# A change to a kernel

A Trainium2 kernel in Tile for eight cores. Each change is traced through the code before it is run; then its result is given, and at the end why.

## The inputs

From the reference program:

~~~python
kernel_name = 'mk_prb_d1_jaxref_r4_2cd30c'
def setup_float32(seed: int=0):
    np.random.seed(seed)
    _w = jnp.asarray
    def _L0_attn_setup():
        import jax, jax.numpy as jnp
        import numpy as np
        NUM_HEADS = 16
        HIDDEN = 256
        HEAD_DIM = HIDDEN // NUM_HEADS
        B, L = (1, 512)
        key = jax.random.key(0)
        ks = jax.random.split(key, 5)
        scale = 1.0 / np.sqrt(HIDDEN)
        x = jax.random.normal(ks[0], (B, L, HIDDEN), dtype=jnp.float32)
        Wq = jax.random.normal(ks[1], (HIDDEN, HIDDEN), dtype=jnp.float32) * scale
        Wk = jax.random.normal(ks[2], (HIDDEN, HIDDEN), dtype=jnp.float32) * scale
        Wv = jax.random.normal(ks[3], (HIDDEN, HIDDEN), dtype=jnp.float32) * scale
        Wo = jax.random.normal(ks[4], (HIDDEN, HIDDEN), dtype=jnp.float32) * scale
        return {'x': x, 'Wq': Wq, 'Wk': Wk, 'Wv': Wv, 'Wo': Wo}
    _L0_attn_in = _L0_attn_setup()
    def _L0_ffn_setup():
        import jax, jax.numpy as jnp
        import numpy as np
        B, S, H, I, E, TOP_K = (1, 512, 256, 512, 8, 2)
        key = jax.random.key(0)
        ks = jax.random.split(key, 6)
        x = jax.random.normal(ks[0], (B, S, H), dtype=jnp.float32)
        Wr = jax.random.normal(ks[1], (H, E), dtype=jnp.float32) * (1.0 / np.sqrt(H))
        br = jnp.zeros((E,), dtype=jnp.float32)
        W1 = jax.random.normal(ks[2], (E, H, I), dtype=jnp.float32) * (1.0 / np.sqrt(H))
        W3 = jax.random.normal(ks[3], (E, H, I), dtype=jnp.float32) * (1.0 / np.sqrt(H))
        W2 = jax.random.normal(ks[4], (E, I, H), dtype=jnp.float32) * (1.0 / np.sqrt(I))
        return {'x': x, 'Wr': Wr, 'br': br, 'W1': W1, 'W3': W3, 'W2': W2}
    _L0_ffn_in = _L0_ffn_setup()
    _d = {'L0_attn_x': _L0_attn_in['x'], 'L0_attn_Wq': _L0_attn_in['Wq'], 'L0_attn_Wk': _L0_attn_in['Wk'], 'L0_attn_Wv': _L0_attn_in['Wv'], 'L0_attn_Wo': _L0_attn_in['Wo'], 'L0_ffn_Wr': _L0_ffn_in['Wr'], 'L0_ffn_br': _L0_ffn_in['br'], 'L0_ffn_W1': _L0_ffn_in['W1'], 'L0_ffn_W3': _L0_ffn_in['W3'], 'L0_ffn_W2': _L0_ffn_in['W2']}
    _x0 = _d['L0_attn_x']
    _d['L0_attn_x'] = jax.random.normal(jax.random.fold_in(jax.random.key(0), 1), (8, 1024, 256), dtype=_x0.dtype)
    del _x0
    return _d
def setup_inputs():
    return {k: jnp.asarray(v).astype(jnp.bfloat16) for k, v in setup_float32(0).items()}
~~~

## The kernel

This version passes the check below. Parts that the changes do not touch are left out, as marked.

~~~python
from contextlib import ExitStack
from concourse import bass, mybir
from concourse.libnrt import (
    TRN2_NUM_CORES_PER_NODE,
    PhysicalAddress,
    get_dma_mask_from_physical,
    logical_to_physical_core_id,
)
from concourse.kernels.custom_comms.operand import DstId, remote_transfer
BF = mybir.dt.bfloat16
F32 = mybir.dt.float32
I32 = mybir.dt.int32
U32 = mybir.dt.uint32
ALU = mybir.AluOpType
ACT = mybir.ActivationFunctionType
AX = mybir.AxisListType
PSUM = bass.MemoryType.PSUM
P = 128
NT = 8
H = 256
NH = 16
NE = 8
CAP = 320
STEPS = ((3, 128), (6, 256), (NT, CAP))
EARLY = 256
NB = 20
PARTS = (tuple((j, 0, P) for j in range(3)), tuple((j, 0, P) for j in range(3, 6)),
         tuple((j, i, i + 64) for j in (6, 7) for i in (0, 64)))
C = 64
NODE = TRN2_NUM_CORES_PER_NODE
ENGINES = 16
def input_shard_spec():
    return {"L0_attn_x": (("core_a", "core_b", "hbm"), None, None)}
def targets(node_id_4):
    phys_of = [logical_to_physical_core_id(lg, node_id_4, trn_type="TRN2") for lg in range(NODE)]
    out = {}
    for lg, ps in enumerate(phys_of):
        pd = phys_of[lg - lg % 8]
        out[ps] = (lg % 8, pd, get_dma_mask_from_physical(ps, pd))
    return out
def bc1(ap, n):
    return ap.unsqueeze(1).to_broadcast([ap.shape[0], n, ap.shape[1]])
def bc2(ap, n):
    return ap.unsqueeze(2).to_broadcast([ap.shape[0], ap.shape[1], n])
class Kernel:
    def __init__(self, tc, ins, out):
        self.tc, self.nc, self.ins, self.out = tc, tc.nc, ins, out
    def iota(self, name, dtype, pattern, base, mul=0):
        n = 1
        for _, k in pattern:
            n *= k
        t = self.cst.tile([P, n], dtype, name=name)
        self.nc.gpsimd.iota(t[:], pattern=pattern, base=base, channel_multiplier=mul,
                            allow_small_or_imprecise_dtypes=True)
        return t
    def load(self):
        nc, ins, big = self.nc, self.ins, self.big
        self.x = big.tile([P, NT, H], BF, name="x")
        xv = ins["L0_attn_x"][0, :, :].rearrange("(t p) h -> p t h", p=P)
        nc.scalar.preload_act_table_set("natural_log_exp_and_others")
        nc.sync.dma_start(out=self.x[:, 0:4, :], in_=xv[:, 0:4, :])
        nc.scalar.dma_start(out=self.x[:, 4:8, :], in_=xv[:, 4:8, :])
        self.wr = big.tile([P, 2, NE], BF, name="wr")
        nc.sync.dma_start(out=self.wr[:], in_=ins["L0_ffn_Wr"][:, :].rearrange("(c p) e -> p c e", p=P))
        self.br = big.tile([P, NE], BF, name="br")
        nc.sync.dma_start(out=self.br[:], in_=ins["L0_ffn_br"][:].partition_broadcast(P))
        self.wraw = []
        self.w1, self.w3, self.w2 = [], [], []
        self.wa = big.tile([P, 5, 6, 512], BF, name="wa", tag="wa")
        self.wb = big.tile([P, 3, 6, 512], BF, name="wb")
        for n in ("Wq", "Wk", "Wv", "Wo"):
            t = big.tile([P, 2, H], BF, name=f"raw{n}")
            if n == "Wv":
                self.load_pair(0)
            nc.sync.dma_start(out=t[:], in_=ins["L0_attn_" + n][:, :].rearrange("(c p) i -> p c i", p=P))
            self.wraw.append(t)
    def load_pair(self, pr, after=None):
        nc, tc, ins = self.nc, self.tc, self.ins
        for e in (2 * pr, 2 * pr + 1):
            w = self.wa[:, e] if e < 5 else self.wb[:, e - 5]
            a, b, c = w[:, 0:2], w[:, 2:4], w[:, 4:6].rearrange("p a (b h) -> p (a b) h", h=H)
            for t, n in ((a, "W1"), (b, "W3"), (c, "W2")):
                i = nc.sync.dma_start(out=t, in_=ins["L0_ffn_" + n][e].rearrange("(c p) i -> p c i", p=P))
                if after is not None:
                    tc.add_manual_dep(i.ins, after.ins.name, mybir.DependencyInfo(
                        mybir.DependencyClass.Sync, mybir.DependencyReason.DATA), reason="leave the DMA queues free")
            self.w1.append(a)
            self.w3.append(b)
            self.w2.append(c)
    def constants(self):
        nc, cst = self.nc, self.cst
        V, G = nc.vector, nc.gpsimd
        self.eps = cst.tile([P, 1], F32, name="eps")
        V.memset(self.eps[:], 1e-5)
        self.ident = cst.tile([P, P], BF, name="ident")
        V.memset(self.ident[:], 1.0)
        G.affine_select(out=self.ident[:], in_=self.ident[:], pattern=[[1, P]], compare_op=ALU.is_equal,
                        fill=0.0, base=0, channel_multiplier=-1)
        self.ones = cst.tile([P, P], BF, name="ones")
        V.memset(self.ones[:], 1.0)
        self.before = cst.tile([P, P], BF, name="before")
# ... lines 102 to 105 left out
        self.sign = cst.tile([P, 8], F32, name="sign")
        V.memset(self.sign[:], 1.0)
        V.memset(self.sign[:].rearrange("p (k a) -> p k a", a=2)[:, :, 1], -1.0)
        self.base = cst.tile([1, 10, 8], BF, name="base")
        self.base1 = cst.tile([1, 10, 8], BF, name="base1")
# ... lines 111 to 118 left out
        self.iota_r = cst.tile([P, P], BF, name="iota_r")
        iota_i = self.iota("iota_i", F32, [[1, P]], 0)
        V.tensor_scalar(out=self.iota_r[:], in0=iota_i[:], scalar1=-63.5, scalar2=None, op0=ALU.add)
# ... lines 122 to 124 left out
        self.mask = cst.tile([P, C], BF, name="mask")
# ... lines 126 to 129 left out
        self.bd = cst.tile([P, 8, 17], BF, name="bd")
# ... lines 131 to 135 left out
        pi = cst.tile([P, 1], I32, name="pi")
        G.iota(pi[:], pattern=[[0, 1]], base=0, channel_multiplier=1)
        par = cst.tile([P, 1], I32, name="par")
        V.tensor_scalar(out=par[:], in0=pi[:], scalar1=16, scalar2=None, op0=ALU.bitwise_and)
        self.parity = cst.tile([P, 2], F32, name="parity")
        V.tensor_scalar(out=self.parity[:, 0:1], in0=par[:], scalar1=0.0, scalar2=None, op0=ALU.is_equal)
        V.tensor_scalar(out=self.parity[:, 1:2], in0=par[:], scalar1=0.0, scalar2=None, op0=ALU.not_equal)
    def bank(self, shape, dtype, name, tag="a"):
        return self.ps.tile(shape, dtype, name=name, tag=tag, bufs={"a": 3, "py": 2, "at": 2, "kv": 1}[tag])
    def keep_warm(self, n, after=()):
        t = self.bank([P, 2, P], F32, "idle", "kv")
        with ExitStack() as st:
            for i in after:
                st.enter_context(self.tc.issue_after(i.ins))
            for _ in range(n):
                i = self.nc.tensor.matmul(t[:], lhsT=self.ones[:], rhs=bc1(self.ones[:], 2), start=True, stop=True)
        return i
    def route(self):
        nc, big, sm = self.nc, self.big, self.sm
        V, x = nc.vector, self.x
        st = sm.tile([P, NT, 6], F32, name="st")
        mv = self.mv = sm.tile([P, NT, 2], F32, name="mv")
        self.keep_warm(10)
        xT = big.tile([P, 2, 2, 512], BF, name="xT", tag="xT_o")
# ... lines 160 to 167 left out
        for kc in range(2):
# ... lines 169 to 178 left out
        sd = sm.tile([P, NT], F32, name="sd")
        rstd = self.rstd = sm.tile([P, NT], F32, name="rstd")
        ln = sm.tile([P, NT], F32, name="ln")
# ... lines 182 to 185 left out
        cs = sm.tile([P, 8], F32, name="cs")
        V.tensor_copy(cs[:], lp[:, 8, :])
        t0 = sm.tile([P, 8, 8], F32, name="t0")
        t1 = sm.tile([P, 8, 8], F32, name="t1")
        V.tensor_tensor(out=t0[:], in0=bc2(mv[:, :, 0], 8), in1=bc1(cs[:], 8), op=ALU.mult)
        V.tensor_tensor(out=t1[:], in0=bc2(sd[:], 8), in1=bc1(self.br[:], 8), op=ALU.mult)
        V.tensor_tensor(out=t0[:], in0=t0[:], in1=t1[:], op=ALU.subtract)
        L = sm.tile([P, 8, 8], F32, name="L")
        V.tensor_tensor(out=L[:], in0=lp[:, 0:8, :], in1=t0[:], op=ALU.subtract)
        top = sm.tile([P, 8, 8], F32, name="top")
        idx = sm.tile([P, 8, 8], U32, name="idx")
# ... lines 197 to 200 left out
        oh = sm.tile([P, 2, 8, 8], F32, name="oh")
        V.tensor_tensor(out=oh[:], in0=idx[:, :, 0:2].rearrange("p t c -> p c t").unsqueeze(3).to_broadcast([P, 2, 8, 8]),
                        in1=self.iota8[:].unsqueeze(1).unsqueeze(1).to_broadcast([P, 2, 8, 8]), op=ALU.is_equal)
        M = sm.tile([P, 10, 8], BF, name="M")
        V.memset(M[:, 8:10, :], 0.0)
        V.tensor_tensor(out=M[:, 0:8], in0=oh[:, 0], in1=oh[:, 1], op=ALU.add)
# ... lines 207 to 221 left out
        ohs = sm.tile([P, 2, 8, 8], F32, name="ohs")
        V.tensor_tensor(out=ohs[:], in0=oh[:], in1=self.sign[:].unsqueeze(1).unsqueeze(1).to_broadcast([P, 2, 8, 8]),
                        op=ALU.mult)
        odd = sm.tile([P, 2, 8], U32, name="odd")
        V.tensor_scalar(out=odd[:], in0=idx2, scalar1=1, scalar2=None, op0=ALU.bitwise_and)
        sg = sm.tile([P, 16], F32, name="sgn")
        V.tensor_scalar(out=sg[:], in0=odd[:].rearrange("p c t -> p (c t)"), scalar1=-2.0, scalar2=1.0, op0=ALU.mult,
                        op1=ALU.add)
        lim = sm.tile([P, 16], F32, name="lim")
        V.scalar_tensor_tensor(out=lim[:].rearrange("p (c t) -> p c t", c=2), in0=idx2, scalar=float(CAP),
                               in1=sg[:].rearrange("p (c t) -> p c t", c=2), op0=ALU.mult, op1=ALU.mult)
        V.scalar_tensor_tensor(out=lim[:], in0=odd[:].rearrange("p c t -> p (c t)"), scalar=-192.0, in1=lim[:],
                               op0=ALU.mult, op1=ALU.add)
        sel = sm.tile([P, 2, 8, 8], F32, name="sel")
        V.tensor_tensor(out=sel[:], in0=pos[:, 0:8, :].unsqueeze(1).to_broadcast([P, 2, 8, 8]), in1=ohs[:], op=ALU.mult)
        slot = sm.tile([P, 16], F32, name="slot")
        V.tensor_reduce(out=slot[:], in_=sel[:].rearrange("p c t e -> p (c t) e"), op=ALU.add, axis=AX.X)
        bq = sm.tile([P, 16], F32, name="bq")
        V.tensor_scalar(out=bq[:], in0=slot[:], scalar1=1.5 * 2 ** 30, scalar2=-1.5 * 2 ** 30, op0=ALU.add, op1=ALU.add)
        rf = sm.tile([P, 16], F32, name="rf")
        V.tensor_tensor(out=rf[:], in0=slot[:], in1=bq[:], op=ALU.subtract)
        ohR = sm.tile([P, 16, P], BF, name="ohR")
        ohB = sm.tile([P, 16, NB], BF, name="ohB")
        rv = sm.tile([P, 3, 16, NB], BF, name="rv")
        def rows(k):
            (nc.gpsimd if k >= 11 else V).tensor_scalar(out=ohR[:, k, :], in0=self.iota_r[:], scalar1=rf[:, k:k + 1],
                                                        scalar2=None, op0=ALU.is_equal)
        for k in range(11, 16):
            rows(k)
        dslot = sm.tile([P, 16], F32, name="dslot")
        V.tensor_tensor(out=dslot[:], in0=slot[:], in1=sg[:], op=ALU.mult)
        rows(0)
        over = sm.tile([P, 16], F32, name="over")
        V.scalar_tensor_tensor(out=over[:], in0=dslot[:], scalar=-256.0, in1=lim[:], op0=ALU.add, op1=ALU.is_gt)
        rows(1)
        bb = sm.tile([P, 16], BF, name="bb")
        V.scalar_tensor_tensor(out=bb[:], in0=over[:], scalar=8192.0, in1=bq[:], op0=ALU.mult, op1=ALU.add)
        rows(2)
        V.tensor_tensor(out=ohB[:], in0=self.iota_b[:].rearrange("p (k b) -> p k b", b=NB), in1=bc2(bb[:], NB),
                        op=ALU.is_equal)
        rows(3)
        V.tensor_scalar(out=rv[:, 0], in0=ohB[:], scalar1=self.p1[:], scalar2=None, op0=ALU.mult)
        V.tensor_tensor(out=rv[:, 1], in0=ohB[:], in1=self.ct[:].rearrange("p (k b) -> p k b", b=NB), op=ALU.mult)
        for k in range(4, 11):
            rows(k)
        tab = self.bank([P, NB], F32, "tab", "py")
        order = [0, 1, 2, 3, 11, 4, 12, 5, 13, 6, 14, 7, 8, 15, 9, 10]
        for k in order:
            for i in range(2):
                self.tabbed = nc.tensor.matmul(tab[:], lhsT=ohR[:, k, :], rhs=rv[:, i, k], start=k + i == 0,
                                               stop=k == 10 and i == 1)
        self.dsti = sm.tile([P, NB], I32, name="dsti")
        V.tensor_scalar(out=self.dsti[:], in0=tab[:], scalar1=-1.0, scalar2=None, op0=ALU.add)
        self.srci = sm.tile([P, NB], I32, name="srci")
        self.routed = V.tensor_scalar(out=self.srci[:], in0=self.dsti[:], scalar1=1023, scalar2=None, op0=ALU.bitwise_and)
        with self.tc.issue_after(self.routed.ins):
            nbx = sm.tile([P, 3, 8], F32, name="nbx")
# ... lines 279 to 282 left out
        with self.tc.issue_after(self.routed.ins):
            w = self.w = sm.tile([P, 2, 8], F32, name="w")
            dm = sm.tile([P, 8], F32, name="dm")
            V.tensor_sub(dm[:], top[:, :, 1], top[:, :, 0])
            V.tensor_tensor(out=dm[:], in0=dm[:], in1=rstd[:], op=ALU.mult)
            self.exps = [nc.scalar.activation(dm[:], dm[:], ACT.Exp)]
            V.tensor_scalar(out=w[:, 0, :], in0=dm[:], scalar1=1.0, scalar2=None, op0=ALU.add)
            V.reciprocal(w[:, 0, :], w[:, 0, :])
            V.tensor_tensor(out=w[:, 1, :], in0=dm[:], in1=w[:, 0, :], op=ALU.mult)
            V.tensor_tensor(out=rv[:, 2], in0=ohB[:], in1=bc2(w[:].rearrange("p c t -> p (c t)"), NB), op=ALU.mult)
            tab = self.bank([P, NB], F32, "tabw", "py")
            for k in range(16):
                i = nc.tensor.matmul(tab[:], lhsT=ohR[:, k, :], rhs=rv[:, 2, k], start=k == 0, stop=k == 15)
            self.keep_warm(8, [i])
            self.gw = sm.tile([P, NB], F32, name="gw")
            nc.scalar.copy(self.gw[:], tab[:])
    def count(self):
        nc, sm, V = self.nc, self.sm, self.nc.vector
        nbx, dslot, lim = self.ranks
        with self.tc.issue_after(self.first.ins):
            for i, (_, n) in enumerate(STEPS):
                V.scalar_tensor_tensor(out=nbx[:, i], in0=nbx[:, i], scalar=float(n), in1=nbx[:, i], op0=ALU.is_gt,
                                       op1=ALU.mult)
            for i in range(2):
                V.tensor_tensor(out=nbx[:, 2], in0=nbx[:, i], in1=nbx[:, 2], op=ALU.max)
            blocks = sm.tile([P, 8], I32, name="blocks")
            V.tensor_scalar(out=blocks[:], in0=nbx[:, 2], scalar1=-1.0, scalar2=0.0, op0=ALU.add, op1=ALU.max)
            V.tensor_scalar(out=blocks[:], in0=blocks[:], scalar1=7, scalar2=None, op0=ALU.logical_shift_right)
            extra = sm.tile([1, 1], I32, name="extra")
            with nc.allow_low_precision(reason="small integers"):
                V.tensor_reduce(out=extra[:], in_=blocks[0:1], op=ALU.add, axis=AX.X)
            rank = sm.tile([P, 16], F32, name="rank")
            V.tensor_tensor(out=rank[:], in0=dslot[:], in1=lim[:], op=ALU.subtract)
            V.tensor_scalar(out=rank[:], in0=rank[:], scalar1=63.5, scalar2=None, op0=ALU.add)
            self.extra = nc.values_load(extra[0:1, 0:1], min_val=0, max_val=56)
        self.rank, self.blocks = rank, blocks
    def xnorm(self):
        nc, big, sm = self.nc, self.big, self.sm
        self.xn = big.tile([P, NT, H], BF, name="xn", tag="xn_kt")
        self.xn_d = nc.dram_tensor("xn_d", [1024, H], BF)
        xv = self.xn_d[:, :].rearrange("(t p) h -> p t h", p=P)
        mr = sm.tile([P, NT], F32, name="mr")
        nc.vector.scalar_tensor_tensor(out=mr[:], in0=self.mv[:, :, 0], scalar=-1.0, in1=self.rstd[:], op0=ALU.mult,
                                       op1=ALU.mult)
        for j in range(NT):
            if j < 4:
                self.rooted = nc.scalar.activation(self.xn[:, j, :], self.x[:, j, :], ACT.Identity, bias=mr[:, j:j + 1],
                                                   scale=self.rstd[:, j:j + 1])
            else:
                with self.tc.issue_after(self.found.ins):
                    (nc.gpsimd if j < 6 else nc.vector).tensor_scalar(
                        out=self.xn[:, j, :], in0=self.x[:, j, :], scalar1=self.mv[:, j, 0:1],
                        scalar2=self.rstd[:, j:j + 1], op0=ALU.subtract, op1=ALU.mult)
            if j % 4 == 3:
                written = nc.sync.dma_start(out=xv[:, j - 3:j + 1], in_=self.xn[:, j - 3:j + 1, :])
        with self.tc.issue_after(written.ins):
            self.load_pair(1)
    def turn_weights(self, i):
        nc = self.nc
        t = self.bank([P, 2, 2, H], BF, "pw", "at")
        for u in range(2):
            for ic in range(2):
                for oc in range(2):
                    nc.tensor.transpose(t[:, u, ic, oc * P:(oc + 1) * P],
                                        self.wraw[i + u][:, oc, ic * P:(ic + 1) * P], self.ident[:])
        return t
    def weights(self, i, t=None):
        nc = self.nc
        t = t or self.turn_weights(i)
        s = self.big.tile([P, 2, 2, H], BF, name=f"wT{i}")
        with self.tc.issue_after(self.rooted.ins):
            nc.scalar.copy(s[:], t[:])
        return [s[:, 0], s[:, 1]]
    def project_qk(self):
        nc, big, wk, tc = self.nc, self.big, self.wk, self.tc
        wT = self.weights(0, self.wT)
        xnT = self.xnT = big.tile([P, 2, 1024], BF, name="xnT", tag="xnT")
        for n in range(2):
            t = self.bank([P, 2, 512], BF, "ptr")
            with ExitStack() as st:
                if n:
                    st.enter_context(tc.issue_after(self.ranked.ins))
                for kc in range(2):
                    for j in range(4):
                        nc.tensor.transpose(t[:, kc, :].rearrange("p (J c i q) -> p J c i q", J=2, c=2, i=2)[:, j // 2, :, j % 2],
                                            self.xn[:, 4 * n + j, kc * P:(kc + 1) * P], self.ident[:])
            nc.scalar.copy(xnT[:, :, 512 * n:512 * n + 512], t[:])
        self.qk = [big.tile([P, 2, 1024], BF, name=f"qk{i}") for i in range(2)]
        for n in range(2):
            for i in range(2):
                for mc in range(2):
                    t = self.bank([P, 512], F32, "pq", "at" if mc else "a")
                    with tc.issue_after((self.tabbed if n else self.ranked).ins):
                        for kc in range(2):
                            nc.tensor.matmul(t[:], lhsT=wT[i][:, kc, mc * P:(mc + 1) * P],
                                             rhs=xnT[:, kc, n * 512:(n + 1) * 512], start=kc == 0, stop=kc == 1)
                    e = wk.tile([P, 512], BF, name="eq", bufs=4)
                    self.exps.append(nc.scalar.activation(e[:], t[:], ACT.Exp))
                    dst = self.qk[i][:, mc, n * 512:(n + 1) * 512]
                    if n == 0:
                        r = wk.tile([P, 512], BF, name="rq", bufs=2)
                        nc.scalar.activation(r[:], t[:], ACT.Relu)
                    with tc.issue_after(self.routed.ins):
                        nc.vector.tensor_scalar(out=e[:], in0=e[:], scalar1=1.0, scalar2=None, op0=ALU.min)
                        if n == 0:
                            nc.vector.tensor_tensor(out=dst, in0=e[:], in1=r[:], op=ALU.add)
                        else:
                            nc.vector.scalar_tensor_tensor(out=dst, in0=t[:], scalar=1.0, in1=e[:], op0=ALU.add,
                                                           op1=ALU.max)
    @staticmethod
    def tile_of(ap, J, c):
        return ap[:, (2 * J + c) * P:(2 * J + c + 1) * P]
    @staticmethod
    def chunk(n):
        return n - n % 4 + n % 4 // 2 + 2 * (n % 2)
    def project_v(self):
        nc, big = self.nc, self.big
        wv, self.wo = self.weights(2)
        flat = big.tile([P, 4 * NH * 2 * 17], F32, name="v")
        nc.gpsimd.memset(flat[:], 0.0)
        v = self.v = flat[:].bitcast(BF).rearrange("p (J c h i d) -> p J c h i d", J=4, c=2, h=NH, i=2)
        for i in range(2):
            nc.gpsimd.memset(v[C * i:C * i + C, :, :, :, i, 16:17], 1.0)
        for J in range(4):
            t = self.bank([P, 2, NH, 16], F32, "pv", "at")
            for c in range(2):
                for kc in range(2):
                    nc.tensor.matmul(t[:, c], lhsT=self.tile_of(self.xnT[:, kc], J, c), rhs=wv[:, kc, :],
                                     start=kc == 0, stop=kc == 1)
            for i in range(2):
                nc.scalar.copy(v[C * i:C * i + C, J, :, :, i, 0:16], t[C * i:C * i + C])
        self.qm = big.tile([P, 2, 16, 2, C], BF, name="qm")
        self.kt = big.tile([P, NT, H], BF, name="kt", tag="xn_kt")
        for n in range(2):
            for mc in range(2):
                for a in range(2):
                    nc.vector.tensor_scalar(out=self.qm[:, mc, 8 * n:8 * n + 8, a, :],
                                            in0=self.qk[0][:, mc, 512 * n:512 * n + 512].rearrange("p (t q) -> p t q", q=C),
                                            scalar1=self.parity[:, a:a + 1], scalar2=None, op0=ALU.mult)
            t = self.bank([P, 4, H], BF, "pk", "at")
            for u in range(4):
                for mc in range(2):
                    nc.tensor.transpose(t[:, u, mc * P:(mc + 1) * P], self.tile_of(self.qk[1][:, mc], 2 * n + u // 2, u % 2),
                                        self.ident[:])
            nc.scalar.copy(self.kt[:, 4 * n:4 * n + 4, :], t[:])
    def gather(self, sb):
        nc = self.nc
        g = self.wk.tile([P, H], BF, name="xg", bufs=12)
        nc.gpsimd.indirect_dma_start(out=g[:], out_offset=None, in_=self.xn_d[:, :],
                                     in_offset=bass.IndirectOffsetOnAxis(ap=self.srci[:, sb:sb + 1], axis=0))
        return g
    def scatter(self, t, sb):
        nc, tc = self.nc, self.tc
        y = self.wk.tile([P, H], BF, name="y", bufs=6)
        nc.scalar.activation(y[:], t[:], ACT.Copy, scale=self.gw[:, sb:sb + 1])
        i = nc.gpsimd.indirect_dma_start(out=self.y_d[:, :], out_offset=bass.IndirectOffsetOnAxis(
            ap=self.dsti[:, sb:sb + 1], axis=0), in_=y[:], in_offset=None, bounds_check=2047, oob_is_err=False)
        for o in self.scatters + self.read:
            tc.declare_no_dep(i.ins, o.ins, reason="disjoint rows")
        self.scatters.append(i)
    def silu(self, out, g):
        with ExitStack() as st:
            for i in self.exps:
                st.enter_context(self.tc.issue_after(i.ins))
            i = self.nc.scalar.activation(out, g, ACT.Silu)
        if self.first_act is None:
            self.first_act = i
    def start_experts(self):
        self.y_d = self.nc.dram_tensor("y_d", [2048, H], BF)
        self.scatters, self.read = [], []
        self.h, self.columns = {}, []
        self.first_act = None
    @staticmethod
    def places(u):
        p = 5 * (u % 4)
        return ((p, p + 4), (p + 1, p + 3), (p + 2,))[u // 4]
    def tokens(self, u):
        nc, wk = self.nc, self.wk
        xT = wk.tile([P, 2, EARLY], BF, name="xgT", bufs=6)
        first = u == 0
        blocks = self.places(u)
        for k, sb in enumerate(blocks):
            xg = self.gather(sb)
            t = self.bank([P, 2, P], BF, "px", "py")
            for kc in range(2):
                i = nc.tensor.transpose(t[:, kc, :], xg[:, kc * P:(kc + 1) * P], self.ident[:])
            dst = xT[:, :, k * P:(k + 1) * P]
            if k % 2 == 0 and not first:
                nc.scalar.copy(dst, t[:])
            else:
                j = nc.vector.tensor_copy(dst, t[:])
                if first:
                    self.first, self.first_pe = j, i
                if first and not k:
                    self.load_pair(2, j)
                    self.load_pair(3, j)
        self.columns.append(xT)
        self.asked = u + 1
    def down(self, parts, sb):
        nc = self.nc
        t = self.bank([P, H], F32, "py", "py")
        n = P // len(parts)
        for ic in range(4):
            for u, (h, e) in enumerate(parts):
                nc.tensor.matmul(t[n * u:n * u + n, :], lhsT=h[:, ic], rhs=self.w2[e][:, ic, :], start=ic == 0,
                                 stop=ic == 3, skip_group_check=True)
        self.scatter(t, sb)
    def unit(self, u):
        nc, wk = self.nc, self.wk
        xT = self.columns.pop(0)
        hT = wk.tile([P, 4, EARLY], BF, name="hT", bufs=4)
        pair = [2 * (u % 4) + i for i in range(2)]
        if u < 8:
            for ic in range(4):
                t = self.bank([P, 2, 2, P], F32, "pg")
                for gu, w in enumerate((self.w1, self.w3)):
                    for i, e in enumerate(pair):
                        for kc in range(2):
                            nc.tensor.matmul(t[:, gu, i], lhsT=w[e][:, kc, ic * P:(ic + 1) * P],
                                             rhs=xT[:, kc, i * P:(i + 1) * P], start=kc == 0, stop=kc == 1)
                s = wk.tile([P, EARLY], BF, name="sg", bufs=4)
                self.silu(s[:], t[:, 0].rearrange("p i s -> p (i s)"))
                nc.vector.tensor_tensor(out=hT[:, ic, :], in0=t[:, 1].rearrange("p i s -> p (i s)"), in1=s[:], op=ALU.mult)
        else:
            for i, e in enumerate(pair):
                t = self.bank([P, 2, 4, 64], F32, "pg")
                for gu, w in enumerate((self.w1[e], self.w3[e])):
                    for ic in range(4):
                        for kc in range(2):
                            nc.tensor.matmul(t[:, gu, ic], lhsT=w[:, kc, ic * P:(ic + 1) * P],
                                             rhs=xT[:, kc, 64 * i:64 * i + 64], start=kc == 0, stop=kc == 1)
                s = wk.tile([P, EARLY], BF, name="sg", bufs=4)
                self.silu(s[:], t[:, 0].rearrange("p i s -> p (i s)"))
                nc.vector.tensor_tensor(out=hT[:, :, 64 * i:64 * i + 64], in0=t[:, 1],
                                        in1=s[:].rearrange("p (i s) -> p i s", i=4), op=ALU.mult)
        self.next_tokens()
        if u:
            self.down_unit(u - 1)
        self.h[u] = hT
    def next_tokens(self):
        if self.asked < 12:
            self.tokens(self.asked)
    def down_unit(self, u):
        h, e = self.h[u], 2 * (u % 4)
        blocks = self.places(u)
        if u < 8:
            for i, sb in enumerate(blocks):
                self.down([(h[:, :, i * P:(i + 1) * P], e + i)], sb)
        else:
            self.down([(h[:, :, 64 * i:64 * i + 64], e + i) for i in range(2)], blocks[0])
    def overflow(self):
        nc, tc, big = self.nc, self.tc, self.big
        V = nc.vector
        n = self.extra
        with tc.If(n > 0):
            w13 = big.tile([P, 2, 2, 512], BF, name="w13x", tag="xn_kt")
            rest = big.tile([P, 4, 512], BF, name="rest", tag="xnT")
            small = big.tile([P, 1152], BF, name="small", tag="small")
# ... lines 541 to 629 left out
    def states(self):
        nc, ps = self.nc, self.ps
        kv = ps.tile([P, 2, 8, 17], F32, name="kv", tag="kv", bufs=1)
        self.state = self.big.tile([P, 15, 2, 8, 17], BF, name="state")
        for n in range(15):
            J, i, c = n // 4, n // 2 % 2, n % 2
            for mc in range(2):
                nc.tensor.matmul(kv[:, mc], lhsT=self.kt[:, 2 * J + c, mc * P:(mc + 1) * P],
                                 rhs=self.v[:, J, c, 8 * mc:8 * mc + 8, i, :], start=n == 0 and mc == 0,
                                 stop=True, skip_group_check=True)
            nc.vector.tensor_tensor(out=self.state[:, n], in0=kv[:],
                                    in1=self.bd[:].unsqueeze(1).to_broadcast([P, 2, 8, 17]), op=ALU.mult)
    def scores(self, J):
        nc, V = self.nc, self.nc.vector
        k = self.qk[1]
        mask = self.mask[:].unsqueeze(1).to_broadcast([P, 8, C])
        ss = self.wk.tile([P, 2, 2, 2, 2, 2, C], BF, name="ss", bufs=2)
        for rp in range(2):
            sc = [self.bank([P, 2, 2, 2, C], F32, "sc", "at") for _ in range(2)]
            for c in range(2):
                for mc in range(2):
                    for i in range(2):
                        for r in range(2):
                            b = 32 * (2 * rp + r)
                            n = self.chunk(4 * J + 2 * i + c)
                            nc.tensor.matmul(sc[r][C * i:C * i + C, c, mc], lhsT=k[b:b + 32, mc, n * C:(n + 1) * C],
                                             rhs=self.qm[b:b + 32, mc, n], start=True, stop=True)
            for r in range(2):
                dst = ss[:, rp, r].rearrange("p c m a q -> p (c m a) q")
                nc.scalar.copy(dst, sc[r][:].rearrange("p c m a q -> p (c m a) q"))
                V.tensor_tensor(out=dst, in0=dst, in1=mask, op=ALU.mult)
        return ss
    def attend(self, J):
        nc, V, wk, q = self.nc, self.nc.vector, self.wk, self.qk[0]
        ss = self.scores(J)
        an = wk.tile([P, 2, NH, 16], BF, name="an", bufs=2)
        for mc in range(2):
            o = self.bank([P, 2, 8, 17], F32, "pa", "at")
            for i in range(2):
                for c in range(2):
                    n = 4 * J + 2 * i + c
                    if n:
                        nc.tensor.matmul(o[C * c:C * c + C, i], lhsT=q[:, mc, self.chunk(n) * C:(self.chunk(n) + 1) * C],
                                         rhs=self.state[:, n - 1, mc], start=i == 0 or n == 2, stop=True, skip_group_check=True)
            for h in range(8):
                for c in range(2):
                    nc.tensor.matmul(o[C * c:C * c + C, :, h, :], lhsT=ss[:, h // 4, h // 2 % 2, c, mc, h % 2],
                                     rhs=self.v[:, J, c, 8 * mc + h], start=False, stop=True,
                                     skip_group_check=True)
            rec = wk.tile([P, 2, 8], F32, name="rec", bufs=3)
            V.tensor_scalar(out=rec[:], in0=o[:, :, :, 16], scalar1=1e-6, scalar2=None, op0=ALU.max)
            V.reciprocal(rec[:], rec[:])
            V.tensor_tensor(out=an[:, :, 8 * mc:8 * mc + 8], in0=o[:, :, :, 0:16],
                            in1=rec[:].unsqueeze(3).to_broadcast([P, 2, 8, 16]), op=ALU.mult)
        sums = []
        for i in range(2):
            t = self.bank([P, 384], F32, "pt", "at")
            tT = t[:, 256:384].bitcast(BF).rearrange("p (c q) -> p c q", c=2)
            af = an[:, i].rearrange("p h d -> p (h d)")
            for kc in range(2):
                nc.tensor.transpose(tT[:, kc, :], af[:, kc * P:(kc + 1) * P], self.ident[:])
            aT = wk.tile([P, 2, P], BF, name="aT", bufs=3)
            V.tensor_copy(aT[:], tT) if J == 3 else nc.scalar.copy(aT[:], tT)
            for kc in range(2):
                nc.tensor.matmul(t[:, 0:256], lhsT=aT[:, kc, :], rhs=self.wo[:, kc, :], start=kc == 0, stop=kc == 1)
            sums.append(t[:, 0:256])
        if J == 3:
            return sums
        for i, t in enumerate(sums):
            V.tensor_tensor(out=self.b[:, 2 * J + i, :], in0=t, in1=self.x[:, 2 * J + i, :], op=ALU.add)
    def finish(self, sums, pieces):
        V = self.nc.vector
        with ExitStack() as st:
            for t, (j, n, yy) in zip(sums, pieces):
                s = self.wk.tile([P, 1, H], BF, name="ys", bufs=4)
                r = self.wk.tile([P, 1, H], BF, name="yr", bufs=2)
                V.tensor_tensor(out=s[:], in0=yy[:, 0], in1=yy[:, 1], op=ALU.add)
                V.tensor_tensor(out=r[:], in0=self.x[:, j:j + 1, :], in1=s[:], op=ALU.add)
                i = V.tensor_tensor(out=self.o[:, j, :], in0=t, in1=r[:, 0], op=ALU.add)
                st.enter_context(self.tc.issue_after(i.ins))
    def loads(self, a, b, n, q):
        yv = self.y_d[:, :].rearrange("(c t p) h -> p c t h", c=2, p=P)
        pieces, loads = [], []
        for j in range(a, b, n):
            yy = self.wk.tile([P, 2, 1, H], BF, name="yy", bufs=4)
            for c in range(2 if n > 1 else 1):
                loads.append(q.dma_start(out=yy[:, c, 0:n], in_=yv[:, c, j:j + n, :]) if n > 1 else
                             q.dma_start(out=yy[:, :, 0], in_=yv[:, :, j]))
            pieces.append((j, n, yy))
        return pieces, loads
    def combine(self, pieces):
        V = self.nc.vector
        for j, n, yy in pieces:
            s = self.wk.tile([P, 1, H], BF, name="ys", bufs=4)
            V.tensor_tensor(out=s[:, 0:n], in0=yy[:, 0, 0:n], in1=yy[:, 1, 0:n], op=ALU.add)
            V.tensor_tensor(out=self.o[:, j:j + n, :], in0=self.b[:, j:j + n, :], in1=s[:, 0:n], op=ALU.add)
    def compute(self, stack):
        tc = self.tc
        self.cst = stack.enter_context(tc.tile_pool(name="cst", bufs=1))
        self.big = stack.enter_context(tc.tile_pool(name="big", bufs=1))
        self.sm = stack.enter_context(tc.tile_pool(name="sm", bufs=1))
        self.wk = stack.enter_context(tc.tile_pool(name="wk", bufs=3))
        self.ps = stack.enter_context(tc.tile_pool(name="ps", bufs=1, space=PSUM))
        with tc.block(schedule_with_timeline_sim=True):
            self.load()
            self.constants()
            self.route()
            self.xnorm()
            self.project_qk()
            self.start_experts()
            with ExitStack() as st:
                for i in self.exps:
                    st.enter_context(tc.issue_after(i.ins))
                self.exps = [tc.nc.scalar.preload_act_table_set("silu_and_others")]
            with tc.high_priority():
                self.tokens(0)
            self.count()
            self.tokens(1)
            self.unit(0)
            def filler():
                st = ExitStack()
                for i in (self.first, self.first_pe, self.first_act):
                    st.enter_context(tc.issue_after(i.ins))
                return st
            self.b = self.big.tile([P, NT, H], BF, name="b")
            self.o = self.big.tile([P, NT, H], BF, name="o", tag="xT_o")
            self.unit(1)
            with filler():
                self.project_v()
                self.states()
            self.unit(2)
            with filler():
                self.attend(0)
            self.unit(3)
            with filler():
                self.attend(1)
            cc = None
            if self.out is not None:
                self.recv = [self.big.tile([P, 7, H], BF, name=f"recv{j}") for j in range(NT)]
                cc = stack.enter_context(tc.collective(replica_groups=[list(range(8))], sems=sum(len(n) for n in PARTS),
                                                       shared_outs=[t[:] for t in self.recv]))
                tc.add_manual_dep(cc.barrier_signals[0], self.scatters[-1].ins.name, mybir.DependencyInfo(
                    mybir.DependencyClass.NoSync, mybir.DependencyReason.DATA), reason="after work of the queue")
            self.unit(4)
            self.overflow()
            pieces, loads = self.loads(0, 3, 1, tc.nc.sync)
            self.read += loads
            self.combine(pieces)
            with filler():
                self.attend(2)
            self.unit(5)
            self.next_tokens()
            self.next_tokens()
            self.unit(6)
            self.next_tokens()
            self.next_tokens()
        tc.no_sync_barrier()
        self.send(cc, 0)
        tc.no_sync_barrier()
        with tc.block(schedule_with_timeline_sim=True):
            self.exps = []
            self.unit(7)
            self.unit(8)
            pieces, loads = self.loads(3, 6, 1, tc.nc.sync)
            self.read += loads
            self.combine(pieces)
            for u in (9, 10, 11):
                self.unit(u)
            self.down_unit(11)
            sums = self.attend(3)
        tc.no_sync_barrier()
        self.send(cc, 1)
        tc.no_sync_barrier()
        with tc.block(schedule_with_timeline_sim=True):
            self.exps = []
            self.finish(sums, self.loads(6, NT, 1, tc.nc.scalar)[0])
        tc.no_sync_barrier()
        self.send(cc, 2)
    def send(self, cc, part):
        nc, tc, out = self.nc, self.tc, self.out
        if out is None:
            return
        pieces = PARTS[part]
        ov = out[:, :, :].rearrange("r (t p) h -> p t r h", p=P)
        sems = cc.sems[sum(len(n) for n in PARTS[:part]):]
        same = targets(0) == targets(1)
        order = mybir.DependencyInfo(mybir.DependencyClass.NoSync, mybir.DependencyReason.DATA)
        for arm in tc.SwitchCoreId([mybir.EngineType.Pool, mybir.EngineType.SP], n=NODE if same else 4 * NODE):
            table = targets(arm.node_id_4 & 1)
            rank, pd, mask = table[arm.pa.phys]
            pa = PhysicalAddress.from_phys(pd)
            n = sum(bin(t[2]).count("1") for t in table.values() if t[1] == pd and t[0])
            if not rank and not part:
                cc.wait_entry_barrier(synchronizes=[])
            a, b = pieces[0][0], pieces[-1][0] + 1
            if not rank and part < 2:
                first = nc.sync.dma_start(out=ov[:, a:b, 0], in_=self.o[:, a:b, :])
            for sem, (j, lo, hi) in zip(sems, pieces):
                got = self.recv[j][lo:hi]
                if rank:
                    cc.remote_dma_fused([remote_transfer(
                        dst_ids=[DstId(rid=pa.rid, pnc=pa.pnc)], dma_engine_mask=mask, remote_sem=sem.sem,
                        src=self.o[lo:hi, j, :], dst=got[:, rank - 1])])
                else:
                    cc.wait_inc(sem, n, acquire=[got])
                    stored = nc.sync.dma_start(out=ov[lo:hi, j, 1:8], in_=got)
                    if part < 2:
                        tc.add_manual_dep(stored.ins, first.ins.name, order, reason="the first of the queue")
            if not rank and part == 2:
                last = nc.sync.dma_start(out=ov[:, a:b, 0], in_=self.o[:, a:b, :])
                tc.add_manual_dep(last.ins, stored.ins.name, order, reason="the last of the queue")
def kernel(tc, ins, outs):
    with ExitStack() as stack:
        k = Kernel(tc, ins, outs[0])
        k.compute(stack)
~~~

## The check

Each version is built for the chip and then run in the instruction-level simulator with its race detector on. The run must end, and the outputs must be finite and agree with the reference within bounds. A version can fail by a data race, a semaphore race, a deadlock, NaN or inf, wrong values, a read of memory that it has not written, or a refusal by the build. The simulator fills memory that was never written with NaN and refuses most reads of bytes that still belong to an earlier tile. Tile gives a tile its slot at its first write; tiles of one tag take their slots in the order in which the code first writes them, while other ready work may be reordered; a deadlock over slots is found when the kernel is built.

## Change 1, to the kernel above

~~~diff
--- before.py
+++ after.py
@@ -293,7 +293,7 @@
             tab = self.bank([P, NB], F32, "tabw", "py")
             for k in range(16):
                 i = nc.tensor.matmul(tab[:], lhsT=ohR[:, k, :], rhs=rv[:, 2, k], start=k == 0, stop=k == 15)
-            self.keep_warm(8, [i])
+            self.keep_warm(4, [i])
             self.gw = sm.tile([P, NB], F32, name="gw")
             nc.scalar.copy(self.gw[:], tab[:])
     def count(self):
@@ -450,6 +450,11 @@
     def start_experts(self):
         self.y_d = self.nc.dram_tensor("y_d", [2048, H], BF)
         self.scatters, self.read = [], []
+        zero = self.sm.tile([P, 2, H], BF, name="zero")
+        self.nc.gpsimd.memset(zero[:], 0.0)
+        for c in range(2):
+            self.nc.sync.dma_start(out=self.y_d[:, :].rearrange("(c t p) h -> p c t h", c=2, p=P)[:, c, 6:8, :], in_=zero[:])
+        self.late = []
         self.h, self.columns = {}, []
         self.first_act = None
     @staticmethod
@@ -486,7 +491,30 @@
             for u, (h, e) in enumerate(parts):
                 nc.tensor.matmul(t[n * u:n * u + n, :], lhsT=h[:, ic], rhs=self.w2[e][:, ic, :], start=ic == 0,
                                  stop=ic == 3, skip_group_check=True)
-        self.scatter(t, sb)
+        if len(parts) == 1:
+            self.scatter(t, sb)
+        else:
+            y = self.wk.tile([P, H], BF, name="yl", bufs=4)
+            nc.scalar.activation(y[:], t[:], ACT.Copy, scale=self.gw[:, sb:sb + 1])
+            self.late.append(y)
+    def late_rows(self):
+        V, sm = self.nc.vector, self.sm
+        dst = self.dsti[:].rearrange("p (a b) -> p a b", b=5)[:, :, 2]
+        row = sm.tile([P, 4], I32, name="lrow")
+        V.tensor_scalar(out=row[:], in0=dst, scalar1=1023, scalar2=None, op0=ALU.bitwise_and)
+        none = sm.tile([P, 4], F32, name="lnone")
+        V.tensor_scalar(out=none[:], in0=dst, scalar1=0.0, scalar2=4096.0, op0=ALU.is_lt, op1=ALU.mult)
+        at = sm.tile([P, 4], F32, name="lat")
+        V.tensor_copy(at[:], row[:])
+        V.tensor_tensor(out=at[:], in0=at[:], in1=none[:], op=ALU.add)
+        rows = sm.tile([P, 2, 4], F32, name="lrows")
+        for i in range(2):
+            V.tensor_scalar(out=rows[:, i], in0=at[:], scalar1=-(6 + i) * 128.0 - 63.5, scalar2=None, op0=ALU.add)
+        self.chosen = sm.tile([P, 2, 4, P], BF, name="chosen")
+        for i in range(2):
+            for p in range(4):
+                V.tensor_scalar(out=self.chosen[:, i, p], in0=self.iota_r[:], scalar1=rows[:, i, p:p + 1], scalar2=None,
+                                op0=ALU.is_equal)
     def unit(self, u):
         nc, wk = self.nc, self.wk
         xT = self.columns.pop(0)
@@ -691,27 +719,33 @@
             aT = wk.tile([P, 2, P], BF, name="aT", bufs=3)
             V.tensor_copy(aT[:], tT) if J == 3 else nc.scalar.copy(aT[:], tT)
             for kc in range(2):
-                nc.tensor.matmul(t[:, 0:256], lhsT=aT[:, kc, :], rhs=self.wo[:, kc, :], start=kc == 0, stop=kc == 1)
+                nc.tensor.matmul(t[:, 0:256], lhsT=aT[:, kc, :], rhs=self.wo[:, kc, :], start=kc == 0, stop=kc == 1,
+                                 skip_group_check=True)
             sums.append(t[:, 0:256])
         if J == 3:
             return sums
         for i, t in enumerate(sums):
             V.tensor_tensor(out=self.b[:, 2 * J + i, :], in0=t, in1=self.x[:, 2 * J + i, :], op=ALU.add)
-    def finish(self, sums, pieces):
+    def partial(self, pieces):
         V = self.nc.vector
-        with ExitStack() as st:
-            for t, (j, n, yy) in zip(sums, pieces):
-                s = self.wk.tile([P, 1, H], BF, name="ys", bufs=4)
-                r = self.wk.tile([P, 1, H], BF, name="yr", bufs=2)
-                V.tensor_tensor(out=s[:], in0=yy[:, 0], in1=yy[:, 1], op=ALU.add)
-                V.tensor_tensor(out=r[:], in0=self.x[:, j:j + 1, :], in1=s[:], op=ALU.add)
-                i = V.tensor_tensor(out=self.o[:, j, :], in0=t, in1=r[:, 0], op=ALU.add)
-                st.enter_context(self.tc.issue_after(i.ins))
+        parts = []
+        for j, n, yy in pieces:
+            s = self.wk.tile([P, 1, H], BF, name="ys", bufs=4)
+            r = self.wk.tile([P, 1, H], BF, name="yr", bufs=2)
+            V.tensor_tensor(out=s[:], in0=yy[:, 0], in1=yy[:, 1], op=ALU.add)
+            V.tensor_tensor(out=r[:], in0=self.x[:, j:j + 1, :], in1=s[:], op=ALU.add)
+            parts.append(r)
+        return parts
+    def finish(self, sums, parts):
+        for i, (t, r) in enumerate(zip(sums, parts)):
+            for p, y in enumerate(self.late):
+                self.nc.tensor.matmul(t, lhsT=self.chosen[:, i, p], rhs=y[:], start=False, stop=True, skip_group_check=True)
+            self.nc.vector.tensor_tensor(out=self.o[:, 6 + i, :], in0=t, in1=r[:, 0], op=ALU.add)
     def loads(self, a, b, n, q):
         yv = self.y_d[:, :].rearrange("(c t p) h -> p c t h", c=2, p=P)
         pieces, loads = [], []
         for j in range(a, b, n):
-            yy = self.wk.tile([P, 2, 1, H], BF, name="yy", bufs=4)
+            yy = self.wk.tile([P, 2, 1, H], BF, name="yy", bufs=5)
             for c in range(2 if n > 1 else 1):
                 loads.append(q.dma_start(out=yy[:, c, 0:n], in_=yv[:, c, j:j + n, :]) if n > 1 else
                              q.dma_start(out=yy[:, :, 0], in_=yv[:, :, j]))
@@ -790,19 +824,18 @@
             self.exps = []
             self.unit(7)
             self.unit(8)
-            pieces, loads = self.loads(3, 6, 1, tc.nc.sync)
-            self.read += loads
-            self.combine(pieces)
-            for u in (9, 10, 11):
-                self.unit(u)
+            pieces, loads = self.loads(3, NT, 1, tc.nc.sync)
+            self.combine(pieces[0:3])
+            parts = self.partial(pieces[3:5])
+            self.late_rows()
+            self.unit(9)
+            sums = self.attend(3)
+            self.unit(10)
+            self.unit(11)
             self.down_unit(11)
-            sums = self.attend(3)
+            self.finish(sums, parts)
         tc.no_sync_barrier()
         self.send(cc, 1)
-        tc.no_sync_barrier()
-        with tc.block(schedule_with_timeline_sim=True):
-            self.exps = []
-            self.finish(sums, self.loads(6, NT, 1, tc.nc.scalar)[0])
         tc.no_sync_barrier()
         self.send(cc, 2)
     def send(self, cc, part):
~~~

### Trace

1. Hunks in order:
- `keep_warm(8, [i])` becomes 4: fewer dummy matmuls into the `kv` bank.
- `start_experts`: new `zero` in `sm`, a Pool memset, two SP DMAs into rows 768..1023 of both halves of `y_d`; `self.late`.
- `down`: two-part blocks write tag `yl` (4 bufs) instead of scattering.
- `late_rows`: `lrow`, `lnone`, `lat`, `lrows`, `chosen`.
- `attend`: `skip_group_check` on the output projection.
- `finish` is split into `partial` and PE additions into the `pt` banks.
- `yy` goes from 4 to 5 bufs.
- Block 2 loads tiles 3..7, runs `attend(3)` after `unit(9)` and calls `finish`. Block 3 and one barrier go.

2. Dummy matmuls. Four `start=True, stop=True` matmuls write a bank that nobody reads under the name `idle`. The values are unaffected.

3. Are rows read that nobody wrote? Units 8..11 no longer scatter, so tokens of tiles 6 and 7 in late blocks leave their `y_d` row unwritten. The view `[:, c, 6:8, :]` is [128, 2, 256], equal to `zero`; c = 0 covers rows 768..1023 and c = 1 rows 1792..2047. These DMAs close the question for tiles 6 and 7. Tiles 3..5 rely, as their removed `self.read` did, on ranks past 255 from the first six tiles going through `overflow`, whose body is partly left out.

4. Can a zero DMA land after a scatter? `declare_no_dep` names only `self.scatters + self.read`, and the zero DMAs are in neither. The first scatter therefore keeps its write-after-write wait. Later scatters, if they are issued behind it on Pool, are covered: even if only the first carries the wait, Pool passes it before issuing the rest. The Trainium skill's DMA page says the full completion count means that the data has landed, so this order is sound.

5. Which scatters precede `loads(3, NT, ...)`? `unit(7)` runs `down_unit(6)` and `unit(8)` runs `down_unit(7)`, the last two-block unit. Later calls are `down_unit(8)` to `down_unit(11)`, all with two parts and no scatter. The loads wait for every scatter, and nothing writes `y_d` afterwards. Dropping `self.read += loads` costs nothing.

6. Late indices. `places(8)` is (2,), then 7, 12 and 17; `rearrange("p (a b) -> p a b", b=5)[:, :, 2]` picks 2, 7, 12, 17, in the order of `self.late`. Token 768 gives 768 - 768 - 63.5 = -63.5, column 0 of `iota_r`; token 1023 with i = 1 gives 63.5, column 127. An empty slot holds -1: 1023 + 4096 = 5119 matches nothing. Half-integers to 63.5 are exact in bf16. The integer AND and the comparison are VectorE operations on SBUF.

7. Is the PSUM addition lost? In `attend(3)` the transposes go to columns 256..383, then kc = 0 starts and kc = 1 adds to columns 0..255. The skill's PSUM page says that a start clears the bits of the bank and that the write then sets its columns. The late matmuls with `start=False` find set bits and add. The two `pt` tiles hold both `at` slots until `finish`. Units 10 and 11 use `a` (`pg`) and `py` (`py`) only, so no bank is taken and no slot cycle forms. Output [128, 256] comes from K = 128 slots, all written by the activation into `yl`.

8. Slots in block 2. `yl`: four tiles, four slots. `yr`: two tiles, two slots. `yy`: tiles 0..2 were consumed by `combine`, and five more fit five slots. `ys` rotates. No cycle appears.

9. `send` 1 and 2 follow `finish` and a barrier; all of `self.o` is written by then. SP, ACT and Pool issue order is not relied on for the data.

10. Space, since several tags are new. `big` in bytes: x 4096, wr 32, br 16, wa 30720, wb 18432, raw 4096, xT_o 4096, xn_kt 4096, xnT 4096, wT0 and wT2 4096, qk 8192, v 8704, qm 8192, b 4096, recv 8 × 3584 = 28672, small 2304, state 8160: 142096.

11. `wk` before: xg 6144, y 3072, xgT 6144, hT 8192, sg 2048, eq 4096, rq 2048, ss 8192, an 2048, rec 192, aT 1536, ys 2048, yr 1024, yy 4096: 50880.

12. `sm` before, without padding: ohR 4096, rv 1920, ohB 640; oh, ohs and sel 1536; t0, t1, L, top and idx 1280; the remaining printed small tiles about 1650: about 11120. `cst`: ident, ones, before and iota_r 1024, iota_i 512, base and base1 320, bd 272, mask 128, small ones about 50, and `iota_b` and `ct`, whose creation is left out but whose 16 × 20 use needs at least 640 each at two bytes: about 3590.

13. The earlier total is at least about 207690, without padding and unseen tiles. The Trainium skill's SBUF page gives 224 KiB less 16 KiB of descriptor scratch, about 208 KiB or 212992 bytes. The passing kernel fits with about 5 KiB to spare.

14. Growth: zero 1024, chosen 2048, yl 4 × 512 = 2048, one more yy 1024, the four small tiles 80: 6224. The removed code frees no tag: `ys` and `yr` remain with the same bufs. New total: about 213910, some 900 bytes over, and unseen tiles only add. Does any tag share with a dead one? `zero`, `chosen` and `yl` have their own names, and their pools stay open throughout `compute`. Nothing closes this.

15. Weighing. The arithmetic, the zero rows, the accumulation bits and the ordering hold. If a core's total count for an expert exceeds `CAP`, overlap between `overflow` and the late blocks could count rows twice, but those lines are left out and the mean count is 256. The one finding is space, met at build time on every schedule; its margin is small and the limit is stated as approximate. The forecast is that the build will find no room in SBUF.

Verdict before the run: the build refuses it (chance of passing: 36 in 100).

### Result

The version was refused by the build.

~~~text
ValueError: Not enough space for pool "wk" with 52.6875 kb per partition, max_allocated=0 in MemoryType.SB. There was 51.3125 kb per partition left
Pool allocated at kernel.py:860
~~~

## Trying a fix

Steps 13 and 14 found this: `yl` and the fifth `yy` raise `wk` from 49.6875 to the message's 52.6875 kb, while `zero` and `chosen` in `sm` shrink the 51.3125 left. The repair must free 1.375 kb; `chosen` (2 kb) can reuse `ohR`, last read in `overflow`.

~~~diff
--- before.py
+++ after.py
@@ -241,5 +241,5 @@
         rf = sm.tile([P, 16], F32, name="rf")
         V.tensor_tensor(out=rf[:], in0=slot[:], in1=bq[:], op=ALU.subtract)
-        ohR = sm.tile([P, 16, P], BF, name="ohR")
+        ohR = sm.tile([P, 16, P], BF, name="ohR", tag="ohR_chosen")
         ohB = sm.tile([P, 16, NB], BF, name="ohB")
         rv = sm.tile([P, 3, 16, NB], BF, name="rv")
@@ -511,5 +511,5 @@
         for i in range(2):
             V.tensor_scalar(out=rows[:, i], in0=at[:], scalar1=-(6 + i) * 128.0 - 63.5, scalar2=None, op0=ALU.add)
-        self.chosen = sm.tile([P, 2, 4, P], BF, name="chosen")
+        self.chosen = sm.tile([P, 2, 4, P], BF, name="chosen", tag="ohR_chosen")
         for i in range(2):
             for p in range(4):
~~~

The shared slot stays 4096 bytes and frees 2048, so 53.3125 kb meet a need of 52.6875. `chosen` is first written in block 2, after the matmuls of `overflow` in the block before, so no slot cycle forms. Hidden until now are the order of the zero DMAs against later scatters, and a possible double count if `overflow` also covers late ranks; the latter likely needs an unusually full expert. Chance of passing: 72 in 100.

The patched version passed the check.

The build now finds room, and the run passes with the late additions in place, which no earlier run reached; it was not run on a chip. The patch cures the space fault for the check and keeps every part of the change. It gives up only separate slots for `ohR` and `chosen`, whose uses lie in different blocks. `yl` could have shared the four slots of `eq` instead. The pass does not show whether `overflow` can count late ranks twice.

## Why change 1 failed

A build fits only if every pool, padding included, stays within what the pools before it leave. The rule comes from the message and from the sizes in the `tile` calls.

Before the change a margin protected these lines. The four small tiles hold 80 bytes, or 128 at 32 bytes each, so `sm` grew by 3200. Adding that back gives a margin of 4864 bytes; it is inferred, not printed. Growth of 3072 + 3200 = 6272 exceeds it by 1408.

On a chip. The build refuses this version, so no program exists and nothing reaches a chip.

The trace in hindsight. The forecast was right, by the true cause. Steps 10 to 14 decided it. The 50880 for `wk` is borne out exactly by the message.

Step 14's "some 900 bytes over" was stated as a floor; the message gives 1408, and padding of the four small tiles accounts for 48 of the gap. The result settles the doubts over unseen tiles and the approximate limit.

Steps 3, 12 and 15 leaned on left-out lines: `overflow`, and the sizes of `iota_b` and `ct`. The double counting raised in step 15 could not show in the failing version, which was not built. The patched version keeps that path and passes on these inputs.

To carry over. When a change adds tiles or raises `bufs` in a kernel whose SBUF is nearly full, sum every pool in bytes with padding: growth in an earlier pool such as `sm` lowers what is left for `wk`.
